# Rework of the per-step schedule, the first-layer aggregate path (one joined buffer) and the TensorE wait bookkeeping in the two-layer graph kernel

A Trainium2 kernel in raw Bass, reviewed for correctness before it was run.

## The reference

~~~python
import numpy as np
import jax
import jax.numpy as jnp
def _softmax(x, axis=-1):
    return jax.nn.softmax(x, axis=axis)
def _gelu(x):
    return jax.nn.gelu(x, approximate=True)
def _silu(x):
    return jax.nn.silu(x)
def _sigmoid(x):
    return jax.nn.sigmoid(x)
def _layernorm(x, axis=-1, eps=1e-05):
    m = jnp.mean(x, axis=axis, keepdims=True)
    v = jnp.var(x, axis=axis, keepdims=True)
    return (x - m) / jnp.sqrt(v + eps)
def _scatter_add(tgt, idx, src, axis=0):
    return tgt.at[idx].add(src)
def _segment_sum(src, seg, n):
    return jax.ops.segment_sum(src, seg, n)
kernel_name = 'mk_adj_resnorm_d2_adj_r2_2effc1'
def setup_inputs(seed: int=0):
    np.random.seed(seed)
    _w = jnp.asarray
    def _rec_inputs():
        import jax
        import jax.numpy as jnp
        _gk = jax.random.key(seed)
        x = -0.000929 + 1 * jax.random.normal(jax.random.fold_in(_gk, 1), (8192, 64), jnp.float32)
        _w = (1.0 + jnp.arange(8192, dtype=jnp.float32)) ** (-0.5)
        _w = _w / _w.mean()
        _pij = jnp.clip(0.00195312 * _w[:, None] * _w[None, :], 0.0, 1.0)
        _a = jax.random.uniform(jax.random.fold_in(_gk, 2), (8192, 8192)) < _pij
        _a = jnp.logical_or(_a, jnp.eye(8192, dtype=bool))
        _af = _a.astype(jnp.float32)
        _af = _af * jax.random.uniform(jax.random.fold_in(_gk, 3), (8192, 8192), jnp.float32, 0.05, 1)
        adj = _af
        return (x, adj)
    x, adj = _rec_inputs()
    def _L0_gnn_setup():
        import jax, jax.numpy as jnp
        import numpy as np
        P_DROP = 0.1
        key = jax.random.key(seed)
        k1, k2, k3 = jax.random.split(key, 3)
        N, D = (8192, 64)
        x = jax.random.normal(k1, (N, D), dtype=jnp.float32)
        adj = jax.random.uniform(k2, (N, N), dtype=jnp.float32)
        u = jax.random.uniform(k3, (N, D), dtype=jnp.float32)
        return {'x': x, 'adj': adj, 'u': u}
    _L0_gnn_all = _L0_gnn_setup()
    _L0_gnn_in = {k: v for k, v in _L0_gnn_all.items() if k in ('u',)}
    del _L0_gnn_all
    def _L1_gnn_setup():
        import jax, jax.numpy as jnp
        import numpy as np
        N, D_IN, D_OUT = (8192, 64, 64)
        AVG_DEG = 32.0
        L2_EPS = 1e-12
        key = jax.random.key(seed)
        kx, ka, kw, kb = jax.random.split(key, 4)
        X = jax.random.normal(kx, (N, D_IN), dtype=jnp.float32)
        adj = (jax.random.uniform(ka, (N, N)) < AVG_DEG / N).astype(jnp.float32)
        bound = 1.0 / np.sqrt(2 * D_IN)
        W = jax.random.uniform(kw, (2 * D_IN, D_OUT), dtype=jnp.float32, minval=-bound, maxval=bound)
        b = jax.random.uniform(kb, (D_OUT,), dtype=jnp.float32, minval=-bound, maxval=bound)
        return {'X': X, 'adj': adj, 'W': W, 'b': b}
    _L1_gnn_all = _L1_gnn_setup()
    _L1_gnn_in = {k: v for k, v in _L1_gnn_all.items() if k in ('W', 'b')}
    del _L1_gnn_all
    return {'x': x, 'adj': adj, 'L0_gnn_u': _L0_gnn_in['u'], 'L1_gnn_W': _L1_gnn_in['W'], 'L1_gnn_b': _L1_gnn_in['b']}
def reference(x, adj, L0_gnn_u, L1_gnn_W, L1_gnn_b):
    import jax
    import jax.numpy as jnp
    def _L0_gnn_ref(x, adj, u):
        import jax, jax.numpy as jnp
        import numpy as np
        P_DROP = 0.1
        keep = (u >= P_DROP).astype(x.dtype)
        x_drop = x * keep / (1.0 - P_DROP)
        return jnp.matmul(adj, x_drop)
    def _L1_gnn_ref(X, adj, W, b):
        import jax, jax.numpy as jnp
        import numpy as np
        N, D_IN, D_OUT = (8192, 64, 64)
        AVG_DEG = 32.0
        L2_EPS = 1e-12
        deg = jnp.clip(jnp.sum(adj, axis=1, keepdims=True) + 1.0, 1.0, None)
        h_neigh = (adj @ X + X) / deg
        concat = jnp.concatenate([X, h_neigh], axis=1)
        z = concat @ W + b
        out = jax.nn.relu(z)
        norm = jnp.linalg.norm(out, axis=1, keepdims=True)
        return out / jnp.maximum(norm, L2_EPS)
    x = _layernorm(x + _L0_gnn_ref(x, adj, L0_gnn_u), axis=-1)
    x = _layernorm(x + _L1_gnn_ref(x, adj, L1_gnn_W, L1_gnn_b), axis=-1)
    return x
_drawn_inputs = setup_inputs
def setup_inputs(seed=0):
    import zlib
    import numpy as np
    out = dict(_drawn_inputs(seed))
    spreads = {}
    factors = {'L1_gnn_b': 3.594}
    for name, (base, spread) in spreads.items():
        noise = np.random.default_rng([zlib.crc32(name.encode()), seed]).standard_normal(out[name].shape)
        drawn = base * np.exp(spread * noise) if base else spread * noise
        out[name] = jnp.asarray(drawn.astype(out[name].dtype))
    for name, factor in factors.items():
        out[name] = (out[name] * factor).astype(out[name].dtype)
    return out
~~~

## The kernel before

This version passed the check below.

~~~python
from collections import namedtuple
from contextlib import ExitStack
import concourse.bass as bass
from concourse import mybir
N, D, P = 8192, 64, 128
BLK = 512
TPB = BLK // P
NB = N // BLK
P_DROP = 0.1
LN_EPS = 1e-5
L2_EPS = 1e-12
SLOTS = 18
KEPT = 12
DEFER = 12
AHEAD = 5
EARLY = 2
CHUNKS = 4
STAGE = 4
Use = namedtuple("Use", "i j slot loads")
def keep_in_sbuf():
    def stay(i, j):
        return range(i, j + 1 if j < DEFER else NB)
    kept, live = set(), [0] * NB
    for i, j in sorted(((i, j) for i in range(NB) for j in range(i, NB)), key=lambda b: (len(stay(*b)), b)):
        if all(live[s] < KEPT for s in stay(i, j)):
            kept.add((i, j))
            for s in stay(i, j):
                live[s] += 1
    return kept
def spread(*lists):
    at = [((n + 0.5) / len(ls), m, x) for m, ls in enumerate(lists) for n, x in enumerate(ls)]
    return [x for _, _, x in sorted(at, key=lambda e: e[:2])]
def step_events(k):
    if k == 0:
        return [("U", j) for j in range(NB)]
    kept = keep_in_sbuf()
    wide = [("U", j) for j in range(k, NB) if (k, j) not in kept]
    band = [("U", j) for j in range(k, NB) if (k, j) in kept]
    low = [("L", j) for j in range(k - 1)]
    pairs = [("C", m, k - 1) for m in range((k + 1) // 2)][::-1] if k - 1 < DEFER else []
    if pairs and k % 2:
        pairs[0] = ("CU",) + pairs[0][1:] + ((band or wide).pop()[1],)
    free = spread(wide, low)
    head, rest = free[:AHEAD], free[AHEAD:]
    hot = [p for p in pairs if all(b in kept or b[0] == k for b in blocks_of(k, p))]
    cold = [p for p in pairs if p not in hot]
    return head + hot[:1] + spread(rest, cold, hot[1:]) + spread(band, [("L", k - 1)])
def closing_order():
    return [NB // 2 - 2, NB // 2 - 1] + list(range(NB // 2 - 3, -1, -1))
def blocks_of(k, ev):
    if ev[0] in "UL":
        return [(k, ev[1])]
    rows = [i for i in (2 * ev[1], 2 * ev[1] + 1) if i <= ev[2]]
    return [(i, ev[2]) for i in rows] + ([(k, ev[3])] if ev[0] == "CU" else [])
def closing_groups(m):
    return [[(i, j) for i in (2 * m, 2 * m + 1) if i <= j] for j in range(max(DEFER, 2 * m), NB)]
def plan():
    kept = keep_in_sbuf()
    groups = [blocks_of(k, ev) for k in range(NB) for ev in step_events(k)]
    groups += [g for m in closing_order() for g in closing_groups(m)]
    order = [b for g in groups for b in g]
    last = {b: n for n, b in enumerate(order)}
    free_at, sums_at, loads_in = [0] * SLOTS, [0] * SLOTS, [0] * SLOTS
    held, uses, loads, sums, met = {}, [], [], 0, set()
    for group in groups:
        begin = len(uses)
        for b in group:
            if b not in held:
                slot = min((s for s in range(SLOTS) if free_at[s] is not None and free_at[s] <= begin),
                           key=lambda s: (free_at[s], s))
                loads.append((b[0], b[1], slot, free_at[slot], sums_at[slot]))
                loads_in[slot] += 1
                free_at[slot] = None
                sums_at[slot] = 0
                held[b] = slot
            slot = held[b]
            if b not in met:
                met.add(b)
                sums += 1
                sums_at[slot] = sums
            uses.append(Use(b[0], b[1], slot, loads_in[slot]))
        for n, b in enumerate(group):
            if begin + n == last[b] or b not in kept:
                free_at[held.pop(b)] = begin + n + 1
    return uses, loads
def graph_layers_kernel(nc: bass.Bass, x: bass.AP, adj: bass.AP, u: bass.AP, w: bass.AP, b: bass.AP, out: bass.AP):
    fp32 = mybir.dt.float32
    ALU = mybir.AluOpType
    ACT = mybir.ActivationFunctionType
    AX = mybir.AxisListType
    PAIRS = NB // 2
    PT = 2 * TPB
    CT = N // P // CHUNKS
    uses, loads = plan()
    events = [step_events(k) for k in range(NB)]
    order = closing_order()
    step_end, group_end, n = [], [], 0
    for k in range(NB):
        for ev in events[k]:
            n += len(blocks_of(k, ev))
            if ev[0] in ("C", "CU"):
                group_end.append(n)
            if ev[0] != "C":
                end = n
        step_end.append(end)
    for m in order:
        n += sum(len(g) for g in closing_groups(m))
        group_end.append(n)
    with ExitStack() as ctx:
        def sb(name, shape):
            return ctx.enter_context(nc.sbuf_tensor(name, shape, fp32))
        def sem(name):
            return ctx.enter_context(nc.semaphore(name))
        adj_slots = sb("adj_slots", [P, SLOTS, TPB, BLK])
        feats = sb("feats", [P, N // P, 2 * D])
        agg2 = sb("agg2", [P, PAIRS, BLK])
        sums = sb("sums", [P, 2 * BLK])
        sums_folded = sb("sums_folded", [P, BLK])
        agg_up = sb("agg_up", [P, BLK])
        agg_low = sb("agg_low", [D, BLK])
        work = sb("work", [P, TPB, D])
        squares = sb("squares", [P, TPB, D])
        stat = sb("stat", [P, 8, PT])
        rdeg = sb("rdeg", [P, N // P])
        ident = sb("ident", [P, P])
        ident_two = sb("ident_two", [P, D])
        ones = sb("ones", [P, 1])
        w_par = sb("w_par", [P, 2, 2 * D])
        bias = sb("bias", [P, D])
        psum = ctx.enter_context(nc.psum_tensor("psum", [P, 8, BLK], fp32))
        UP = [psum[:, 0, :], psum[:, 2, :]]
        LOW = [psum[:, 1, :], psum[:, 3, :]]
        COL = [psum[:, 4, :], psum[:, 5, :]]
        NAT = psum[:, 6, :]
        X1T = psum[:, 7, :]
        operands = sums[:, :].rearrange("p (r n) -> p r n", r=2)
        rows_work, rows_squares, *results = [feats[:, n * PT:(n + 1) * PT, 0:D] for n in range(4)]
        x_stage = adj_slots[:, SLOTS - STAGE:SLOTS - STAGE // 2].rearrange("p s t n -> p (s t n)")
        u_stage = adj_slots[:, SLOTS - STAGE // 2:].rearrange("p s t n -> p (s t n)")
        slot_loaded = [sem(f"slot_loaded{s}") for s in range(SLOTS)]
        xu_loaded = [sem(f"xu_loaded{c}") for c in range(CHUNKS)]
        const_loaded = sem("const_loaded")
        masked = sem("masked")
        xd_ready = sem("xd_ready")
        consts_made = sem("consts_made")
        block_used = sem("block_used")
        summed = sem("summed")
        folded = sem("folded")
        up_out = sem("up_out")
        low_out = sem("low_out")
        nat_done = sem("nat_done")
        nat_read = sem("nat_read")
        ln_var = sem("ln_var")
        ln_std = sem("ln_std")
        x1_ready = sem("x1_ready")
        col_out = sem("col_out")
        x1t_done = sem("x1t_done")
        x1t_out = sem("x1t_out")
        z_done = sem("z_done")
        z_read = sem("z_read")
        agg_ready = sem("agg_ready")
        sq_ready = sem("sq_ready")
        norm_ready = sem("norm_ready")
        result_ready = sem("result_ready")
        stored = [sem(f"stored{q}") for q in range(2)]
        made = sem("made")
        dve_did = sem("dve_did")
        block = ctx.enter_context(nc.Block())
        @block.sync
        def _(sp):
            def load_xu(c):
                part = slice(c * CT * D, (c + 1) * CT * D)
                sp.dma_start(x_stage[:, part], x[:, part]).then_inc(xu_loaded[c], 16)
                sp.dma_start(u_stage[:, part], u[:, part]).then_inc(xu_loaded[c], 16)
            load_xu(0)
            staged = True
            for n, (i, j, slot, used, added) in enumerate(loads):
                if staged and slot >= SLOTS - STAGE:
                    sp.wait_ge(xd_ready, 2 * CHUNKS)
                    staged = False
                if used:
                    sp.wait_ge(block_used, used)
                if added:
                    sp.wait_ge(summed, added)
                sp.dma_start(adj_slots[:, slot], adj[i, j]).then_inc(slot_loaded[slot], 16)
                if n in (2, 4, 6):
                    load_xu(n // 2)
                if n == 8:
                    for par in range(2):
                        own, agg = (1 - par) * D, par * D
                        sp.wait_ge(consts_made, 1)
                        sp.dma_start(w_par[agg:agg + D, par, 0:D], w[D:2 * D, :]).then_inc(const_loaded, 16)
                        sp.dma_start(w_par[own:own + D, par, 0:D], w[D:2 * D, :]).then_inc(const_loaded, 16)
                        sp.dma_start(w_par[own:own + D, par, D:2 * D], w[0:D, :]).then_inc(const_loaded, 16)
                    sp.dma_start(bias[:, :], b.partition_broadcast(P)).then_inc(const_loaded, 16)
        @block.gpsimd
        def _(pool):
            nc.gpsimd.memset(ident[:, :], 0.0).then_inc(made, 1)
            nc.gpsimd.memset(w_par[:, :, :], 0.0).then_inc(made, 1)
            nc.gpsimd.memset(ones[:, :], 1.0).then_inc(made, 1)
            nc.gpsimd.memset(agg2[0:D, 0, :], 0.0).then_inc(made, 1)
            pool.wait_ge(made, 4)
            nc.gpsimd.affine_select(out=ident[:, :], in_=ident[:, :], compare_op=ALU.not_equal, fill=1.0,
                                    base=0, pattern=[[-1, P]], channel_multiplier=1).then_inc(made, 1)
            pool.wait_ge(made, 5)
            nc.gpsimd.tensor_tensor(ident_two[:, :], ident[:, 0:D], ident[:, D:2 * D],
                                    ALU.add).then_inc(consts_made, 1)
        @block.scalar
        def _(act):
            for c in range(CHUNKS):
                tiles = slice(c * CT, (c + 1) * CT)
                part = slice(c * CT * D, (c + 1) * CT * D)
                act.wait_ge(masked, c + 1)
                nc.scalar.activation(feats[:, tiles, 0:D], u_stage[:, part].rearrange("p (t d) -> p t d", d=D),
                                     ACT.Copy, scale=1.0 / (1.0 - P_DROP)).then_inc(xd_ready, 1)
                nc.scalar.copy(feats[:, tiles, D:2 * D],
                               x_stage[:, part].rearrange("p (t d) -> p t d", d=D)).then_inc(xd_ready, 1)
            for k in range(NB):
                act.wait_ge(block_used, step_end[k])
                if k >= 1:
                    act.wait_ge(nat_done, k)
                nc.scalar.copy(agg_up[:, :], UP[k % 2]).then_inc(up_out, 1)
                if k >= 1:
                    nc.scalar.copy(agg_low[:, :], LOW[k % 2][0:D, :]).then_inc(low_out, 1)
                    half = (k % 2) * D
                    nc.scalar.copy(agg2[half:half + D, k // 2, :], LOW[k % 2][D:2 * D, :]).then_inc(low_out, 1)
                act.wait_ge(ln_var, k + 1)
                nc.scalar.activation(stat[:, 3, 0:TPB], stat[:, 2, 0:TPB], ACT.Sqrt).then_inc(ln_std, 1)
            def finish(q):
                act.wait_ge(sq_ready, 2 * q + 1)
                nc.scalar.activation(stat[:, 1, :], stat[:, 0, :], ACT.Sqrt).then_inc(norm_ready, 1)
                act.wait_ge(sq_ready, 2 * q + 2)
                nc.scalar.activation(stat[:, 5, :], stat[:, 4, :], ACT.Sqrt).then_inc(norm_ready, 1)
                act.wait_ge(result_ready, q + 1)
                act.dma_start(out[:, order[q] * PT * D:(order[q] + 1) * PT * D].rearrange("p (t d) -> p t d", d=D),
                              results[q % 2]).then_inc(stored[q % 2], 16)
            for q, m in enumerate(order):
                act.wait_ge(x1t_done, q + 1)
                act.wait_ge(folded, NB)
                if q >= 1:
                    act.wait_ge(z_done, q)
                nc.scalar.copy(operands[D:2 * D, 0, :], X1T[D:2 * D, :]).then_inc(x1t_out, 1)
                nc.scalar.copy(operands[0:D, 1, :], X1T[0:D, :]).then_inc(x1t_out, 1)
                if q >= 1:
                    finish(q - 1)
            finish(PAIRS - 1)
            for q in range(2):
                act.wait_ge(stored[q], 16 * (PAIRS // 2))
        @block.vector
        def _(dve):
            did = [0]
            def then(ins):
                did[0] += 1
                ins.then_inc(dve_did, 1)
                dve.wait_ge(dve_did, did[0])
            def wide(a, t):
                return a.unsqueeze(2).to_broadcast([P, t, D])
            for c in range(CHUNKS):
                part = slice(c * CT * D, (c + 1) * CT * D)
                dve.wait_ge(xu_loaded[c], 32)
                nc.vector.scalar_tensor_tensor(out=u_stage[:, part], in0=u_stage[:, part], scalar=P_DROP,
                                               in1=x_stage[:, part], op0=ALU.is_ge,
                                               op1=ALU.mult).then_inc(masked, 1)
            use = iter(uses)
            added = [0]
            grouped = [0]
            def add_rows(v, first):
                dve.wait_ge(slot_loaded[v.slot], 16 * v.loads)
                left, right = (adj_slots[:, v.slot, t:t + 2].rearrange("p t n -> p (t n)") for t in (0, 2))
                if added[0]:
                    dve.wait_ge(summed, added[0])
                if first and added[0]:
                    dve.wait_ge(folded, v.i)
                added[0] += 1
                if first:
                    nc.vector.tensor_tensor(sums[:, :], left, right, ALU.add).then_inc(summed, 1)
                else:
                    then(nc.vector.tensor_tensor(sums[:, :], sums[:, :], left, ALU.add))
                    nc.vector.tensor_tensor(sums[:, :], sums[:, :], right, ALU.add).then_inc(summed, 1)
            def fold_rows(k):
                dve.wait_ge(summed, added[0])
                if k >= 1:
                    dve.wait_ge(nat_done, k)
                nc.vector.tensor_tensor(sums_folded[:, :], sums[:, 0:BLK], sums[:, BLK:2 * BLK],
                                        ALU.add).then_inc(folded, 1)
            def centre_and_square(h, sq, total, t):
                then(nc.vector.tensor_reduce(total, h, AX.X, ALU.add))
                then(nc.vector.scalar_tensor_tensor(out=h, in0=wide(total, t), scalar=-1.0 / D, in1=h,
                                                    op0=ALU.mult, op1=ALU.add))
                then(nc.vector.tensor_tensor(sq, h, h, ALU.mult))
                then(nc.vector.tensor_reduce(total, sq, AX.X, ALU.add))
            def norm_rows(k):
                tiles = slice(k * TPB, (k + 1) * TPB)
                h = work[:, :, :]
                agg = NAT[:, 0:TPB * D].rearrange("p (t d) -> p t d", d=D)
                dve.wait_ge(nat_done, k + 1)
                dve.wait_ge(xd_ready, 2 * CHUNKS)
                if k >= 1:
                    dve.wait_ge(x1_ready, k)
                then(nc.vector.tensor_tensor(h, agg, feats[:, tiles, D:2 * D], ALU.add))
                then(nc.vector.tensor_scalar(rdeg[:, tiles], NAT[:, TPB * D:TPB * D + TPB], 1.0, 1.0,
                                             ALU.add, ALU.max))
                nc.vector.reciprocal(rdeg[:, tiles], rdeg[:, tiles]).then_inc(nat_read, 1)
                centre_and_square(h, squares[:, :, :], stat[:, 0, 0:TPB], TPB)
                nc.vector.tensor_scalar(stat[:, 2, 0:TPB], stat[:, 0, 0:TPB], 1.0 / D, LN_EPS, ALU.mult,
                                        ALU.add).then_inc(ln_var, 1)
                dve.wait_ge(ln_std, k + 1)
                then(nc.vector.reciprocal(stat[:, 5, 0:TPB], stat[:, 3, 0:TPB]))
                nc.vector.tensor_tensor(feats[:, tiles, D:2 * D], h, wide(stat[:, 5, 0:TPB], TPB),
                                        ALU.mult).then_inc(x1_ready, 1)
            def add_column(m, j):
                g = grouped[0]
                top = 2 * D if 2 * m + 1 <= j else D
                row = min(j, 2 * m + 1)
                dve.wait_ge(block_used, group_end[g])
                if row >= 1:
                    dve.wait_ge(low_out, 2 * row)
                else:
                    dve.wait_ge(consts_made, 1)
                if g:
                    dve.wait_ge(col_out, g)
                nc.vector.tensor_tensor(agg2[0:top, m, :], COL[g % 2][0:top, :], agg2[0:top, m, :],
                                        ALU.add).then_inc(col_out, 1)
                grouped[0] += 1
            for k in range(NB):
                first = True
                for e, ev in enumerate(events[k]):
                    if e == EARLY and k >= 1:
                        norm_rows(k - 1)
                    if ev[0] in ("C", "CU"):
                        vs = [next(use) for _ in range(len(blocks_of(k, ev)))]
                        add_column(ev[1], ev[2])
                        if ev[0] == "CU":
                            add_rows(vs[-1], first)
                            first = False
                    else:
                        add_rows(next(use), first)
                        first = False
                fold_rows(k)
            norm_rows(NB - 1)
            def finish(q):
                m = order[q]
                tiles = slice(m * PT, (m + 1) * PT)
                z = psum[:, 2 * (q % 2):2 * (q % 2) + 2, :].rearrange("p r (c w) -> p (r c) w", w=2 * D)
                own = feats[:, tiles, D:2 * D]
                y = results[q % 2]
                dve.wait_ge(z_done, q + 1)
                if q >= 1:
                    dve.wait_ge(result_ready, q)
                if q >= 2:
                    dve.wait_ge(stored[q % 2], 16 * (q // 2))
                then(nc.vector.tensor_tensor(rows_work, z[:, :, 0:D], wide(rdeg[:, tiles], PT), ALU.mult))
                nc.vector.tensor_tensor(rows_work, z[:, :, D:2 * D], rows_work, ALU.add).then_inc(z_read, 1)
                dve.wait_ge(z_read, q + 1)
                then(nc.vector.tensor_tensor(rows_work, rows_work,
                                             bias[:, :].unsqueeze(1).to_broadcast([P, PT, D]), ALU.add))
                then(nc.vector.scalar_tensor_tensor(out=rows_squares, in0=rows_work, scalar=0.0,
                                                    in1=rows_work, op0=ALU.max, op1=ALU.mult))
                then(nc.vector.tensor_reduce(stat[:, 0, :], rows_squares, AX.X, ALU.add))
                nc.vector.tensor_scalar(stat[:, 0, :], stat[:, 0, :], L2_EPS * L2_EPS, None,
                                        ALU.max).then_inc(sq_ready, 1)
                dve.wait_ge(norm_ready, 2 * q + 1)
                then(nc.vector.reciprocal(stat[:, 2, :], stat[:, 1, :]))
                then(nc.vector.scalar_tensor_tensor(out=rows_work, in0=rows_work, scalar=0.0,
                                                    in1=wide(stat[:, 2, :], PT), op0=ALU.max, op1=ALU.mult))
                then(nc.vector.tensor_tensor(rows_work, rows_work, own, ALU.add))
                centre_and_square(rows_work, rows_squares, stat[:, 3, :], PT)
                nc.vector.tensor_scalar(stat[:, 4, :], stat[:, 3, :], 1.0 / D, LN_EPS, ALU.mult,
                                        ALU.add).then_inc(sq_ready, 1)
                dve.wait_ge(norm_ready, 2 * q + 2)
                then(nc.vector.reciprocal(stat[:, 6, :], stat[:, 5, :]))
                nc.vector.tensor_tensor(y, rows_work, wide(stat[:, 6, :], PT),
                                        ALU.mult).then_inc(result_ready, 1)
            grouped_in_steps = grouped[0]
            dve.wait_ge(x1_ready, NB)
            dve.wait_ge(block_used, step_end[-1])
            dve.wait_ge(const_loaded, 7 * 16)
            for q, m in enumerate(order):
                g = grouped[0]
                dve.wait_ge(block_used, group_end[g])
                dve.wait_ge(col_out, grouped_in_steps)
                dve.wait_ge(low_out, 2 * (NB - 1))
                if q >= 1:
                    dve.wait_ge(z_done, q)
                nc.vector.tensor_tensor(operands[0:D, 0, :], COL[g % 2][0:D, :], agg2[0:D, m, :],
                                        ALU.add).then_inc(agg_ready, 1)
                nc.vector.tensor_tensor(operands[D:2 * D, 1, :], COL[g % 2][D:2 * D, :], agg2[D:2 * D, m, :],
                                        ALU.add).then_inc(agg_ready, 1)
                grouped[0] += 1
                if q >= 1:
                    finish(q - 1)
            finish(PAIRS - 1)
        @block.tensor
        def _(pe):
            use = iter(uses)
            grouped = [0]
            def arrived(v):
                pe.wait_ge(slot_loaded[v.slot], 16 * v.loads)
                return adj_slots[:, v.slot]
            def up(k, v, halves, seen, todo):
                blk = arrived(v)
                if v.i == 0 and v.j % (NB // CHUNKS) == 0:
                    pe.wait_ge(xd_ready, 2 * (v.j // (NB // CHUNKS)) + 2)
                for t, h in enumerate(halves):
                    todo[h] -= 1
                    yield nc.tensor.matmul(UP[k % 2][h * D:(h + 1) * D, :], feats[:, v.j * TPB + t, 0:D],
                                           blk[:, t, :], start=not seen[h], stop=not todo[h])
                    seen[h] = True
            def column(bank, v, seen, last):
                blk = arrived(v)
                h = v.i % 2
                for t in range(TPB):
                    yield nc.tensor.matmul(bank[h * D:(h + 1) * D, :], feats[:, v.j * TPB + t, D:2 * D],
                                           blk[:, t, :], start=not seen[h], stop=last and t == TPB - 1)
                    seen[h] = True
            def turn_back(k):
                pe.wait_ge(up_out, k + 1)
                if k >= 1:
                    pe.wait_ge(low_out, 2 * k)
                    pe.wait_ge(nat_read, k)
                else:
                    pe.wait_ge(consts_made, 1)
                for c in range(TPB):
                    cols = slice(c * P, (c + 1) * P)
                    nc.tensor.matmul(NAT[:, c * D:(c + 1) * D], agg_up[:, cols], ident_two[:, :],
                                     start=True, stop=k == 0)
                    if k >= 1:
                        nc.tensor.matmul(NAT[:, c * D:(c + 1) * D], agg_low[:, cols], ident[0:D, 0:D],
                                         start=False, stop=True)
                pe.wait_ge(folded, k + 1)
                for c in range(TPB):
                    done = nc.tensor.matmul(NAT[:, TPB * D + c:TPB * D + c + 1], sums_folded[:, c * P:(c + 1) * P],
                                            ones[:, :], start=True, stop=True)
                done.then_inc(nat_done, 1)
            for k in range(NB):
                if k >= 2:
                    pe.wait_ge(up_out, k - 1)
                    if k >= 3:
                        pe.wait_ge(low_out, 2 * (k - 2))
                seen = [False, False]
                todo = [0, 0]
                for ev in events[k]:
                    for h in ((0, 1, 0, 1) if ev[0] == "U" else (1, 1, 1, 1) if ev[0] == "CU" else ()):
                        todo[h] += 1
                assert min(todo) > 0
                lows, lows_todo = 0, TPB * k
                for e, ev in enumerate(events[k]):
                    if e == EARLY and k >= 1:
                        turn_back(k - 1)
                    if ev[0] == "U":
                        for done in up(k, next(use), (0, 1, 0, 1), seen, todo):
                            pass
                        done.then_inc(block_used, 1)
                    elif ev[0] == "L":
                        v = next(use)
                        blk = arrived(v)
                        pe.wait_ge(x1_ready, v.j + 1)
                        for t in range(TPB):
                            done = nc.tensor.matmul(LOW[k % 2], feats[:, v.j * TPB + t, :], blk[:, t, :],
                                                    start=not lows, stop=lows == lows_todo - 1)
                            lows += 1
                        done.then_inc(block_used, 1)
                    else:
                        g = grouped[0]
                        vs = [next(use) for _ in range(len(blocks_of(k, ev)))]
                        pe.wait_ge(x1_ready, ev[2] + 1)
                        if g >= 2:
                            pe.wait_ge(col_out, g - 1)
                        fresh = [False, False]
                        one = column(COL[g % 2], vs[0], fresh, True)
                        two = (up(k, vs[1], (1, 1, 1, 1), seen, todo) if ev[0] == "CU"
                               else column(COL[g % 2], vs[1], fresh, True))
                        for done_one, done in zip(one, two):
                            pass
                        done_one.then_inc(block_used, 1)
                        done.then_inc(block_used, 1)
                        grouped[0] += 1
            def turn_x1(q):
                m = order[q]
                pe.wait_ge(x1_ready, 2 * m + 2)
                if q >= 1:
                    pe.wait_ge(x1t_out, 2 * q)
                for c in range(TPB):
                    for par in range(2):
                        half = (1 - par) * D
                        done = nc.tensor.matmul(X1T[half:half + D, c * P:(c + 1) * P],
                                                feats[:, (2 * m + par) * TPB + c, D:2 * D], ident[:, :],
                                                start=True, stop=True)
                done.then_inc(x1t_done, 1)
            def times_w(q):
                pe.wait_ge(agg_ready, 2 * q + 2)
                pe.wait_ge(x1t_out, 2 * q + 2)
                if q >= 2:
                    pe.wait_ge(z_read, q - 1)
                for par in range(2):
                    for c in range(TPB):
                        done = nc.tensor.matmul(psum[:, 2 * (q % 2) + par, c * P:(c + 1) * P],
                                                operands[:, par, c * P:(c + 1) * P],
                                                w_par[:, par, :], start=True, stop=True)
                done.then_inc(z_done, 1)
            pe.wait_ge(const_loaded, 7 * 16)
            in_steps = grouped[0]
            for q, m in enumerate(order):
                turn_x1(q)
                g = grouped[0]
                if q >= 2:
                    pe.wait_ge(agg_ready, 2 * (q - 1))
                else:
                    pe.wait_ge(col_out, in_steps - 1 + q)
                fresh = [False, False]
                ended = 0
                for pair in closing_groups(m):
                    j = pair[0][1]
                    vs = [next(use) for _ in pair]
                    pe.wait_ge(x1_ready, j + 1)
                    runs = [column(COL[g % 2], v, fresh, j == NB - 1) for v in vs]
                    for dones in zip(*runs):
                        pass
                    for done in dones:
                        done.then_inc(block_used, 1)
                    if ended < 2 <= ended + len(pair):
                        if q == 0:
                            turn_back(NB - 1)
                        else:
                            times_w(q - 1)
                    ended += len(pair)
                grouped[0] += 1
            times_w(PAIRS - 1)
def kernel(x, adj, L0_gnn_u, L1_gnn_W, L1_gnn_b):
    import numpy as np
    import concourse.bacc as bacc
    from concourse.bass_utils import run_bass_kernel_spmd
    def by_tiles(a):
        return np.ascontiguousarray(np.asarray(a).reshape(N // P, P, D).transpose(1, 0, 2)).reshape(P, -1)
    nc = bacc.Bacc("TRN2", target_bir_lowering=False, num_devices=1)
    arrays = {
        "x": by_tiles(x),
        "adj": np.ascontiguousarray(
            np.asarray(adj).reshape(NB, BLK, NB, TPB, P).transpose(0, 2, 4, 3, 1)),
        "u": by_tiles(L0_gnn_u),
        "w": np.ascontiguousarray(L1_gnn_W),
        "b": np.ascontiguousarray(L1_gnn_b),
    }
    args = [nc.dram_tensor(f"in_{name}", a.shape, mybir.dt.float32, kind="ExternalInput").ap()
            for name, a in arrays.items()]
    out = nc.dram_tensor("out", (P, N // P * D), mybir.dt.float32, kind="ExternalOutput").ap()
    graph_layers_kernel(nc, *args, out)
    r = run_bass_kernel_spmd(nc, [{f"in_{name}": a for name, a in arrays.items()}], core_ids=[0])
    got = r.results[0]["out"]
    return np.ascontiguousarray(got.reshape(P, N // P, D).transpose(1, 0, 2)).reshape(N, D)
~~~

## The change

The change retunes the block order (DEFER, AHEAD, EARLY, and runs of two in `spread`). It replaces `agg_up` and `agg_low` with a single `agg1`: VectorE adds the lower half of the LOW bank into it, so turning back needs four matmuls instead of eight. It also trims TensorE waits by dropping the `up_out` wait at the head of a step and by remembering which `x1_ready` level is already known, so that a level is waited for only once.

~~~diff
--- before.py
+++ after.py
@@ -10,11 +10,11 @@
 LN_EPS = 1e-5
 L2_EPS = 1e-12
 SLOTS = 18
 KEPT = 12
-DEFER = 12
-AHEAD = 5
-EARLY = 2
+DEFER = 13
+AHEAD = 8
+EARLY = 3
 CHUNKS = 4
 STAGE = 4
 Use = namedtuple("Use", "i j slot loads")
 def keep_in_sbuf():
@@ -26,10 +26,11 @@
             kept.add((i, j))
             for s in stay(i, j):
                 live[s] += 1
     return kept
+RUN = 2
 def spread(*lists):
-    at = [((n + 0.5) / len(ls), m, x) for m, ls in enumerate(lists) for n, x in enumerate(ls)]
+    at = [((n - n % RUN + 0.5) / len(ls), m, x) for m, ls in enumerate(lists) for n, x in enumerate(ls)]
     return [x for _, _, x in sorted(at, key=lambda e: e[:2])]
 def step_events(k):
     if k == 0:
         return [("U", j) for j in range(NB)]
@@ -115,10 +116,9 @@
         feats = sb("feats", [P, N // P, 2 * D])
         agg2 = sb("agg2", [P, PAIRS, BLK])
         sums = sb("sums", [P, 2 * BLK])
         sums_folded = sb("sums_folded", [P, BLK])
-        agg_up = sb("agg_up", [P, BLK])
-        agg_low = sb("agg_low", [D, BLK])
+        agg1 = sb("agg1", [P, BLK])
         work = sb("work", [P, TPB, D])
         squares = sb("squares", [P, TPB, D])
         stat = sb("stat", [P, 8, PT])
         rdeg = sb("rdeg", [P, N // P])
@@ -147,8 +147,9 @@
         summed = sem("summed")
         folded = sem("folded")
         up_out = sem("up_out")
         low_out = sem("low_out")
+        joined = sem("joined")
         nat_done = sem("nat_done")
         nat_read = sem("nat_read")
         ln_var = sem("ln_var")
         ln_std = sem("ln_std")
@@ -218,11 +219,10 @@
             for k in range(NB):
                 act.wait_ge(block_used, step_end[k])
                 if k >= 1:
                     act.wait_ge(nat_done, k)
-                nc.scalar.copy(agg_up[:, :], UP[k % 2]).then_inc(up_out, 1)
+                nc.scalar.copy(agg1[:, :], UP[k % 2]).then_inc(up_out, 1)
                 if k >= 1:
-                    nc.scalar.copy(agg_low[:, :], LOW[k % 2][0:D, :]).then_inc(low_out, 1)
                     half = (k % 2) * D
                     nc.scalar.copy(agg2[half:half + D, k // 2, :], LOW[k % 2][D:2 * D, :]).then_inc(low_out, 1)
                 act.wait_ge(ln_var, k + 1)
                 nc.scalar.activation(stat[:, 3, 0:TPB], stat[:, 2, 0:TPB], ACT.Sqrt).then_inc(ln_std, 1)
@@ -282,8 +282,12 @@
                 if k >= 1:
                     dve.wait_ge(nat_done, k)
                 nc.vector.tensor_tensor(sums_folded[:, :], sums[:, 0:BLK], sums[:, BLK:2 * BLK],
                                         ALU.add).then_inc(folded, 1)
+            def join_low(k):
+                dve.wait_ge(up_out, k + 1)
+                nc.vector.tensor_tensor(agg1[0:D, :], LOW[k % 2][0:D, :], agg1[0:D, :],
+                                        ALU.add).then_inc(joined, 1)
             def centre_and_square(h, sq, total, t):
                 then(nc.vector.tensor_reduce(total, h, AX.X, ALU.add))
                 then(nc.vector.scalar_tensor_tensor(out=h, in0=wide(total, t), scalar=-1.0 / D, in1=h,
                                                     op0=ALU.mult, op1=ALU.add))
@@ -313,9 +317,9 @@
                 top = 2 * D if 2 * m + 1 <= j else D
                 row = min(j, 2 * m + 1)
                 dve.wait_ge(block_used, group_end[g])
                 if row >= 1:
-                    dve.wait_ge(low_out, 2 * row)
+                    dve.wait_ge(low_out, row)
                 else:
                     dve.wait_ge(consts_made, 1)
                 if g:
                     dve.wait_ge(col_out, g)
@@ -324,8 +328,10 @@
                 grouped[0] += 1
             for k in range(NB):
                 first = True
                 for e, ev in enumerate(events[k]):
+                    if e == 1 and k >= 2:
+                        join_low(k - 1)
                     if e == EARLY and k >= 1:
                         norm_rows(k - 1)
                     if ev[0] in ("C", "CU"):
                         vs = [next(use) for _ in range(len(blocks_of(k, ev)))]
@@ -336,8 +342,9 @@
                     else:
                         add_rows(next(use), first)
                         first = False
                 fold_rows(k)
+            join_low(NB - 1)
             norm_rows(NB - 1)
             def finish(q):
                 m = order[q]
                 tiles = slice(m * PT, (m + 1) * PT)
@@ -378,9 +385,9 @@
             for q, m in enumerate(order):
                 g = grouped[0]
                 dve.wait_ge(block_used, group_end[g])
                 dve.wait_ge(col_out, grouped_in_steps)
-                dve.wait_ge(low_out, 2 * (NB - 1))
+                dve.wait_ge(low_out, NB - 1)
                 if q >= 1:
                     dve.wait_ge(z_done, q)
                 nc.vector.tensor_tensor(operands[0:D, 0, :], COL[g % 2][0:D, :], agg2[0:D, m, :],
                                         ALU.add).then_inc(agg_ready, 1)
@@ -393,8 +400,13 @@
         @block.tensor
         def _(pe):
             use = iter(uses)
             grouped = [0]
+            known = [0]
+            def x1_known(j):
+                if j >= known[0]:
+                    known[0] = j + 1
+                    x1_known(j)
             def arrived(v):
                 pe.wait_ge(slot_loaded[v.slot], 16 * v.loads)
                 return adj_slots[:, v.slot]
             def up(k, v, halves, seen, todo):
@@ -415,29 +427,24 @@
                     seen[h] = True
             def turn_back(k):
                 pe.wait_ge(up_out, k + 1)
                 if k >= 1:
-                    pe.wait_ge(low_out, 2 * k)
+                    pe.wait_ge(joined, k)
                     pe.wait_ge(nat_read, k)
                 else:
                     pe.wait_ge(consts_made, 1)
                 for c in range(TPB):
                     cols = slice(c * P, (c + 1) * P)
-                    nc.tensor.matmul(NAT[:, c * D:(c + 1) * D], agg_up[:, cols], ident_two[:, :],
-                                     start=True, stop=k == 0)
-                    if k >= 1:
-                        nc.tensor.matmul(NAT[:, c * D:(c + 1) * D], agg_low[:, cols], ident[0:D, 0:D],
-                                         start=False, stop=True)
+                    nc.tensor.matmul(NAT[:, c * D:(c + 1) * D], agg1[:, cols], ident_two[:, :],
+                                     start=True, stop=True)
                 pe.wait_ge(folded, k + 1)
                 for c in range(TPB):
                     done = nc.tensor.matmul(NAT[:, TPB * D + c:TPB * D + c + 1], sums_folded[:, c * P:(c + 1) * P],
                                             ones[:, :], start=True, stop=True)
                 done.then_inc(nat_done, 1)
             for k in range(NB):
-                if k >= 2:
-                    pe.wait_ge(up_out, k - 1)
-                    if k >= 3:
-                        pe.wait_ge(low_out, 2 * (k - 2))
+                if k >= 3:
+                    pe.wait_ge(low_out, k - 2)
                 seen = [False, False]
                 todo = [0, 0]
                 for ev in events[k]:
                     for h in ((0, 1, 0, 1) if ev[0] == "U" else (1, 1, 1, 1) if ev[0] == "CU" else ()):
@@ -453,18 +460,18 @@
                         done.then_inc(block_used, 1)
                     elif ev[0] == "L":
                         v = next(use)
                         blk = arrived(v)
-                        pe.wait_ge(x1_ready, v.j + 1)
+                        x1_known(v.j)
                         for t in range(TPB):
                             done = nc.tensor.matmul(LOW[k % 2], feats[:, v.j * TPB + t, :], blk[:, t, :],
                                                     start=not lows, stop=lows == lows_todo - 1)
                             lows += 1
                         done.then_inc(block_used, 1)
                     else:
                         g = grouped[0]
                         vs = [next(use) for _ in range(len(blocks_of(k, ev)))]
-                        pe.wait_ge(x1_ready, ev[2] + 1)
+                        x1_known(ev[2])
                         if g >= 2:
                             pe.wait_ge(col_out, g - 1)
                         fresh = [False, False]
                         one = column(COL[g % 2], vs[0], fresh, True)
@@ -476,9 +483,9 @@
                         done.then_inc(block_used, 1)
                         grouped[0] += 1
             def turn_x1(q):
                 m = order[q]
-                pe.wait_ge(x1_ready, 2 * m + 2)
+                x1_known(2 * m + 1)
                 if q >= 1:
                     pe.wait_ge(x1t_out, 2 * q)
                 for c in range(TPB):
                     for par in range(2):
~~~

## The check

The check is the build for the chip, then a run in the instruction-level simulator with its race detector on. The run must end, and the outputs must be finite and agree with the reference within bounds. The ways it can end:

A. it passes
B. a data race: two accesses to the same memory (SBUF, PSUM or DRAM) that nothing orders, a PSUM bank conflict among them
C. a semaphore race: a wait that different increments can meet, or an increment or clear that is not ordered with a wait and can change what the wait sees
D. deadlock or hang: instructions wait on each other for ever, whether the build finds the cycle, the simulator stops, or the run times out
E. NaN or inf turns up in an output or on the way
F. wrong values: finite, but they differ from the reference by more than the check allows
G. a read of memory that was never written or still holds another tile's data, or an access out of bounds
H. the build refuses the kernel: no space, an operand or instruction that the hardware rules do not allow, or a check of the builder such as low-precision accumulation
I. the chip stops the program with an error

## The review, before the run

**x1 in `feats[:, tiles, D:2*D]`: least trust.** VectorE writes it at the end of `norm_rows(k)`, with `.then_inc(x1_ready, 1)`. TensorE reads it in L events, in C and CU events, and in `turn_x1`. Each of these three sites used to have its own `pe.wait_ge(x1_ready, ...)`. All three now call `x1_known`, whose body is:

`if j >= known[0]: known[0] = j + 1; x1_known(j)`

The inner call finds `j >= j + 1` false and returns. No path through the helper emits a wait. The only `x1_ready` wait left on TensorE is in the closing groups, `pe.wait_ge(x1_ready, j + 1)`, for j from 13 up.

Another chain might still order the read, so step 1 is worked out here.
- Row 0 keeps (0,0) to (0,4) in slots 0-4. Row 1 keeps (1,1) to (1,5).
- The wide blocks of step 1 are j = 6..15, and the head is the first eight. The ninth event (e = 8) is `("CU", 0, 0, 5)`.
- TensorE runs `turn_back(0)` at e = 3, then five U blocks, then the CU. The CU's four column matmuls read `feats[:, 0..3, D:2*D]`.
- VectorE writes those tiles in `norm_rows(0)`, also at e = 3 and after `nat_done`.
- The head loads use slots 16, 17 and 5-10, and the CU's own block (1,5) uses slot 11. Their `summed` waits are at most 12. Step 0 alone makes 16 sums, all before `norm_rows(0)`.
- `col_out` is not waited for, because g = 0.
- `up_out`, `folded` 1 and `consts_made` all precede `norm_rows(0)`'s result.
- (0,0) was loaded in step 0.

Nothing orders the VectorE write against the TensorE read. Five U blocks of PE work probably let the write land first in time, so the values may well be right. The pair is still unordered, and a detector that works by ordering should report it. Were the read early, it would see the raw x that ScalarE copied there, so the result would be finite but wrong.

Later steps have the same shape. The first hot C follows the eight-event head, and `col_out` g-1 reaches only an earlier step's column. Some late L reads may be covered through slot reuse and `summed`, but that does not help the CU in step 1.

**`agg1`: safe.** ScalarE writes after `nat_done >= k`, when the previous `turn_back` has finished reading. `join_low` waits for `up_out, k + 1`. `turn_back` waits for `joined, k`, and `join_low(1)` is the first increment, so the counts match.

**UP reuse without the `up_out, k - 1` wait: safe.** `turn_back(k-2)` in step k-1 already waited for it.

**LOW reuse: safe.** The upper half is covered by `low_out, k - 2`, the lower half by `joined` in `turn_back(k-2)`.

**LOW bank shared by two readers.** `join_low` on partitions 0-63 and the ScalarE `agg2` copy on 64-127 can overlap in one bank. The Trainium skill's PSUM page says different quadrants of a bank may be accessed together, so this is legal. A whole-bank check would be stricter.

**`low_out` counts: safe.** There is now one increment per k >= 1. Waits of `row`, `k - 2` and `NB - 1` fit.

**Deadlock: none seen.** `join_low(k-1)` in step k needs `step_end[k-1]` and `nat_done` k-1, both from earlier TensorE work. `e == EARLY` is reached in every step.

**Order, space and numerics.** All engines take the order from the same `step_events` and `plan`. The kept set stays at or below 12 in the `live` count of `keep_in_sbuf`, against 18 slots. SBUF shrinks by one buffer. `ident_two` sums both halves of `agg1`, which now include LOW.

Chances: A 0.05, B 0.85, C 0.01, D 0.02, E 0.01, F 0.03, G 0.01, H 0.02, I 0.00.

Forecast: B

## The result

The version failed with a data race.

~~~text
RaceCondition: Single-core race (core 0)
WRITE(feats) without proper synchronization with prior op READ(feats) which is PE instruction #105, but this WRITE is only synchronized with PE instructions through #84.
Prior Instruction I-3513 :  PE Matmult wait:S[slot_loaded0]>=16 out=[dt.float32@psum_set+2048:[[4096, 64], [1, 512]]] in=[dt.float32@adj_slots_set:[[36864, 128], [1, 512]], dt.float32@feats_set+64:[[8192, 128], [1, 64]]] start_tensor_calc=True stop_tensor_calc=False tile_size=(128, 64) tile_position=(0, 0) 
Current Instruction I-1299 : DVE TensorTensor wait:S[dve_did]>=24 out=[dt.float32@feats_set+64:[[8192, 128], [128, 4], [1, 64]]] in=[dt.float32@work_set:[[256, 128], [1, 256]], dt.float32@stat_set+40:[[64, 128], [1, 4], [0, 64]]] op=AluOpType.mult  update:S[x1_ready]++1
~~~

## The repair

A later version passed the same check. Against the failing version:

~~~diff
--- before.py
+++ after.py
@@ -405,7 +405,7 @@
             def x1_known(j):
                 if j >= known[0]:
                     known[0] = j + 1
-                    x1_known(j)
+                    pe.wait_ge(x1_ready, j + 1)
             def arrived(v):
                 pe.wait_ge(slot_loaded[v.slot], 16 * v.loads)
                 return adj_slots[:, v.slot]
@@ -519,7 +519,7 @@
                 for pair in closing_groups(m):
                     j = pair[0][1]
                     vs = [next(use) for _ in pair]
-                    pe.wait_ge(x1_ready, j + 1)
+                    x1_known(j)
                     runs = [column(COL[g % 2], v, fresh, j == NB - 1) for v in vs]
                     for dones in zip(*runs):
                         pass
~~~

## Which parts matter

Each of these was run through the same check:

- only the part of the repair at lines 408 to 408 (from `x1_known(j)`) of the failing version: passed the check
- only the part of the repair at lines 522 to 522 (from `pe.wait_ge(x1_ready, j + 1)`) of the failing version: failed with a data race, as before

## Why

The fault is the body of the new helper on TensorE:

`if j >= known[0]: known[0] = j + 1; x1_known(j)` (three lines in the code).

It records level `j + 1` as known and then calls itself. The inner call tests `j >= j + 1`, which is false, and returns. No call ever emits a wait. The L events, the C and CU events and `turn_x1` all lost their `pe.wait_ge(x1_ready, ...)` to this helper. Only the closing groups kept a direct wait.

The tool's message can be placed exactly by counting matmuls from 1.
- Step 0 has 16 U events of four matmuls each, which gives 64.
- In step 1 the events e = 0, 1, 2 are U events, which brings the count to 76.
- At e = 3 = `EARLY`, `turn_back(0)` issues 4 + 4 matmuls, which brings it to 84. The last of them carries `.then_inc(nat_done, 1)`.
- The five U events e = 3 to 7 add 20, which brings it to 104.
- Matmul 105 is the first one of `("CU", 0, 0, 5)`.

The operands agree with this. `feats_set+64` is tile 0, columns D to 2D. `adj_slots_set` at offset 0 with `slot_loaded0` >= 16 is slot 0, which holds block (0,0). `psum_set+2048` is 4 × 512 elements, the start of `COL[0]`, written on 64 partitions.

The other side is the last instruction of `norm_rows(0)`, the write of `feats[:, tiles, D:2 * D]` that increments `x1_ready`. Its wait `dve_did` >= 24 also counts out. Step 0 makes 15 calls of `then`, the two U events after the first in step 1 make 2, and `norm_rows(0)` makes 7 up to the reciprocal.

That write waited for `nat_done` >= 1, so it is ordered after TensorE only through #84. Matmul 105 waited only for `slot_loaded0`. Nothing orders the pair in either direction, and the detector reports it.

In the repair, line 408 replaces the inner call with `pe.wait_ge(x1_ready, j + 1)`. The CU event has `ev[2]` = 0, so TensorE now waits for `x1_ready` >= 1 before matmul 105. The increment comes with the write itself, so the read is really ordered after it. This cures the fault rather than hiding it. Remembering the level is sound, because `x1_ready` only rises and a wait for a higher level covers the lower ones. The run with line 408 alone passed, so this line is sufficient.

Line 522 replaces the closing groups' direct wait with `x1_known(j)`. It has nothing to do with the fault: alone it failed as before. With the helper still empty it even removes TensorE's last `x1_ready` wait. Together with line 408 it only drops repeated waits.

The message names one pair. The evidence does not list which later reads of x1 were also unordered, nor what values the failing version would have produced. The joined `agg1`, the removed `up_out` wait and the new schedule constants are the same in the version that passed.

## On a chip

It could do harm: the Trainium skill ("Trainium Architecture — The Big Picture") says engines run in parallel and meet only through semaphores, so the four column matmuls of the CU, of which 105 is the first and reads tile 0, could read tiles 0-3 before VectorE writes them. By the code those columns would still hold the raw x that ScalarE copied there, which gives finite wrong values. No chip run is shown, so how often the timing would go wrong is not settled.

## The review in hindsight

The review was right, and named the helper, the step, the event and the letter. Two steps decided it. First it read the body of `x1_known` instead of its name: "No path through the helper emits a wait." Then it did not stop there, but asked whether slot reuse, `summed`, `col_out`, `up_out`, `folded` or `consts_made` still ordered the read, and worked step 1 out until "Nothing orders the VectorE write against the TensorE read." The tool's #84 and #105 are the `turn_back(0)` and the CU that it placed.

One remark had no support: "Five U blocks of PE work probably let the write land first in time, so the values may well be right." No timing was worked out for it. The tool lists the matmul's read as the prior operation and the VectorE write as the current one, which points the other way. The forecast did not depend on it.

## What to carry to other kernels

When a change moves waits into a helper that skips the ones already met, read the helper's body and confirm that some path still emits the wait. Then take the first consumer behind it and count instructions on both engines. List every remaining wait on the consumer, and see whether any of them reaches the producer's write. A producer ordered after an earlier instruction of the consumer's engine, here through `nat_done`, says nothing about the instructions that engine issues later.
